# A change to a kernel

A Trainium2 kernel in raw Bass for eight cores. Each change is traced through the code before it is run; then its result is given, and at the end why.

## The inputs

The reference program's inputs, by name, type and shape, before any split over the cores:

~~~text
x: float32 [8, 1024, 128]
adj: int32 [1024, 1024]
L0_gnn_Wq: float32 [128, 128]
L0_gnn_bq: float32 [128]
L0_gnn_Wk: float32 [128, 128]
L0_gnn_bk: float32 [128]
L0_gnn_Wv: float32 [128, 128]
L0_gnn_bv: float32 [128]
L0_gnn_Wo: float32 [128, 128]
L0_gnn_bo: float32 [128]
L0_gnn_gamma: float32 [128]
L0_gnn_beta: float32 [128]
L1_gnn_W: float32 [128, 128]
L1_gnn_a: float32 [256, 1]
L2_gnn_wq: float32 [128, 128]
L2_gnn_bq: float32 [128]
L2_gnn_wk: float32 [128, 128]
L2_gnn_bk: float32 [128]
L2_gnn_wv: float32 [128, 128]
L2_gnn_bv: float32 [128]
L2_gnn_wo: float32 [128, 128]
L2_gnn_bo: float32 [128]
L3_gnn_W: float32 [8, 128, 16]
L3_gnn_a_src: float32 [8, 16]
L3_gnn_a_dst: float32 [8, 16]
L3_gnn_beta_tilde: float32 []
L3_gnn_W_out: float32 [128, 128]
~~~

## The kernel

This version passes the check below. Parts that the changes do not touch are left out, as marked.

~~~python
from contextlib import ExitStack
import numpy as np
import concourse.bass as bass
from concourse import mybir
F32 = mybir.dt.float32
F32R = mybir.dt.float32r
BF16 = mybir.dt.bfloat16
I32 = mybir.dt.int32
ACT = mybir.ActivationFunctionType
ALU = mybir.AluOpType
AX = mybir.AxisListType
P = 128
B, N, D = 8, 1024, 128
T = N // P
HALF = 512
NH = N // HALF
# ... lines 17 to 28 left out
UNITS0 = 2 * NH * T
CHUNKS0 = NH * T
# ... lines 31 to 45 left out
CHUNKS3 = H3 * T // 4
REFILL = 3
SHARED = (3, 5, 9, 12)
G0_DONE = 13
FACTORS_SPREAD = (2, 3, 0, 1, 7, 4, 5, 6)
ROW_TILE = 32
FACTORS_KEPT = (3, 7, 2, 6)
def by_gpsimd(n):
    return (2, 3) if n in SHARED else (3,)
POOL_ORDER = [(n, k) for n in range(CHUNKS3) for k in by_gpsimd(n)]
VECTOR_ORDER = [(0, 2), (1, 2), (0, 0), (0, 1), (1, 0), (1, 1)]
VECTOR_ORDER += [(n, k) for n in range(2, T - 2) for k in range(4) if k not in by_gpsimd(n)]
VECTOR_ORDER += [(n, k) for k in range(4) for n in range(T - 2, T) if k not in by_gpsimd(n)]
VECTOR_ORDER += [(T, 0), (T, 1), (T + 1, 0), (T + 1, 1), (T, 2)]
VECTOR_ORDER += [(n, k) for n in range(T + 2, CHUNKS3 - 2) for k in range(4) if k not in by_gpsimd(n)]
VECTOR_ORDER += [(n, k) for k in range(4) for n in range(CHUNKS3 - 2, CHUNKS3) if k not in by_gpsimd(n)]
def tiles_until(order, n):
    return 1 + max(at for at, (m, _) in enumerate(order) if m <= n)
WQ, WK, WV, WO = 0, 1, 2, 3
WOUT3 = 8
MATRICES = ["L0_gnn_Wq", "L0_gnn_Wk", "L0_gnn_Wv", "L0_gnn_Wo", "L2_gnn_wq", "L2_gnn_wk", "L2_gnn_wv",
            "L2_gnn_wo", "L3_gnn_W_out"]
COLS = ["L0_gnn_bq", "L0_gnn_bk", "L2_gnn_bq", "L2_gnn_bk"]
ROWS = ["L0_gnn_bv", "L0_gnn_bo", "L0_gnn_gamma", "L0_gnn_beta", "L2_gnn_bv", "L2_gnn_bo",
        "L1_gnn_a", "L3_gnn_a_src", "L3_gnn_a_dst"]
SQUARE = len(MATRICES)
# ... lines 72 to 78 stand in the diff
    "g_ready edge_ready maskN_ready v3_zero "
    "dve_link act_link pool_link "
    "k_psum q_psum k0_ready q0_ready k_hi q_hi k_split q_split stack_psum k_stacked q_stacked "
    "var_ready isd_ready h_ready hT_psum hT_ready v_psum v_ready "
    "s0_ready e0_done p0_ready z0_done pv0_done z0_read rz0_ready ctx0_read ctx0_added o0_psum o0_read "
    "d1_psum s1_psum v1_psum v1_ready z1_ready s1_shifted dm1_ready r1_ready c1_ready p1_ready n1_psum neg1_ready e1_ready "
    "s2_ready nm2_ready p2_ready t2_psum t2_even t2_odd pv2_done rz2_ready rzT2_psum rzT2_ready ctx2_ready o2_psum o2_read "
    "degree_ready degree_psum empty_ready hsum_psum "
    "d3_psum s3_psum v3_psum dmax3_ready s3_shifted r3_ready sums3_read dmaxb3_psum dm3_ready c3_ready nc3_ready "
    "r3_psum fac3_ready v3_ready "
    "p3_ready t3_ready p3_pool pv3_done o3_ready on3_psum on3_read cn3_ready cT3_psum cT3_ready o3_psum x_done")
class Links:
    def __init__(self, eng, sem):
        self.eng, self.sem, self.n = eng, sem, 0
    def __call__(self, ins):
        self.n += 1
        ins.then_inc(self.sem, 1)
        self.eng.wait_ge(self.sem, self.n)
def blocks(ap):
    return ap.rearrange("p (t d) -> p t d", d=P)
def spread(ap, n):
    return ap.unsqueeze(2).broadcast_to((ap.shape[0], ap.shape[1], n))
def repeat(ap, n):
    return ap.unsqueeze(1).broadcast_to((ap.shape[0], n, ap.shape[1]))
def build(nc, a, out):
    with ExitStack() as ctx:
# ... lines 105 to 117 left out
        rows = sb("rows", [P, A3_DST + 1, P])
# ... lines 119 to 128 left out
        xin = sb("xin", [P, N])
        xs = sb("xs", [P, N])
        hn = sb("hn", [P, N])
# ... lines 132 to 136 left out
        pT = [tA[:], tC[:], xin[:], pair[:, 0, :], pair[:, 1, :], tB[:], hn[:], hT[:]]
        mask_free = maskB[:].rearrange("p t n -> p (t n)").bitcast(F32)
        fac3 = {3: pair[:, 0, :], 7: pair[:, 1, :], 6: xin[:], 2: mask_free[:, 0:N]}
        empty_row = mask_free[0:1, N:2 * N]
        scratch = pair[:, 1, :]
        cn3 = hn[:]
# ... lines 143 to 152 left out
        tiles1 = [ring[:, i, :] for i in range(RING)] + [xin[:], vn[:]]
# ... lines 154 to 174 left out
        psum = ctx.enter_context(nc.psum_tensor("psum", [P, 3, N], F32))
        acc = ctx.enter_context(nc.psum_tensor("acc", [P, NH, HALF], F32))
        def slot0(u):
            return (u if u < O0_AT else u + 1) % 3
        slot = [psum[:, i, :] for i in range(3)]
# ... lines 180 to 185 left out
        def block_at(b):
            return slice(b * P, (b + 1) * P)
        def pieces3(k):
            return slice(PIECES3[k][0] * P, (PIECES3[k][-1] + 1) * P)
# ... lines 190 to 213 left out
        hx = hn[:]
# ... lines 215 to 217 left out
        S = {name: sem(name) for name in SIGNALS.split()}
# ... lines 219 to 222 left out
        def _(sp):
            for i in range(NH):
                cs = slice(i * HALF, (i + 1) * HALF)
                sp.dma_start(xin[:, cs], a["x"][:, cs]).then_inc(S[f"x_in{i}"], 16)
# ... lines 227 to 239 left out
            for i in range(NH):
                cs = slice(i * HALF, (i + 1) * HALF)
                sp.wait_ge(S["x_done"], i + 1)
                sp.dma_start(out[:, cs], xs[:, cs]).then_inc(S["x_stored"], 16)
            sp.wait_ge(S["x_stored"], NH * 16)
        n_weights = 16 * 4
        @block.gpsimd
        def _(pool):
            link = Links(pool, S["pool_link"])
            isds = [0]
            def inverse_deviation(i):
                ts = slice(i * T // 2, (i + 1) * T // 2)
                inverse_deviation_of(ts)
            def inverse_deviation_of(ts):
                isds[0] += 1
                pool.wait_ge(S["var_ready"], isds[0])
                link(pool.tensor_scalar(rstd[:, ts], mv[:, ts, 1], LN_EPS, None, ALU.add))
                pool.tensor_tensor(rstd[:, ts], rstd[:, ts], minus_half[:, ts],
                                   ALU.pow).then_inc(S["isd_ready"], 1)
            def inverse_sums2(b):
                us = slice(b * H0, (b + 1) * H0)
                pool.wait_ge(S["p2_ready"], (b + 1) * H0)
                link(pool.tensor_scalar(rz2[:, us], z2[:, us], 1e-30, None, ALU.max))
                link(pool.tensor_tensor(rz2[:, us], rz2[:, us], minus_one[:], ALU.pow))
                if b >= 2:
                    pool.wait_ge(S["rzT2_psum"], b - 1)
                pool.tensor_copy(rz2_of(b).rearrange("p (h d) -> p h d", d=DH0),
                                 spread(rz2[:, us], DH0)).then_inc(S["rz2_ready"], 1)
            link(pool.memset(ident[:], 0.0))
            link(pool.affine_select(out=ident[:], in_=ident[:], compare_op=ALU.not_equal, fill=1.0, base=0,
                                    pattern=[[-1, P]], channel_multiplier=1))
            pool.memset(minus_half[:], -0.5)
            pool.memset(minus_one[:], -1.0)
            pool.memset(ones[:], 1.0)
            pool.memset(onesB[:], 1.0)
            pool.memset(pick_k[:].bitcast(F32), 0.0)
            link(pool.memset(pick_q[:].bitcast(F32), 0.0))
            pool.tensor_copy(identB[:], ident[:])
            for picked, at in ((pick_k, 1), (pick_k, 3), (pick_q, 2), (pick_q, 3)):
                last = pool.tensor_copy(picked[:, :, at, :], ident[:].rearrange("p (h f) -> p h f", h=H0))
# ... lines 280 to 291 stand in the diff
                    pool.wait_ge(S["mask0_ready"], c + 1)
                if CAPPED.index(u) >= 2:
                    pool.wait_ge(S["p0_ready"], CAPPED[CAPPED.index(u) - 2] + 1)
                pool.tensor_scalar(cap(u), maskB[:, c, half * HALF:(half + 1) * HALF], E_HI, E_LO, ALU.add,
                                   ALU.max).then_inc(S["cap_ready"], 1)
            for m in range(CHUNKS0):
# ... lines 298 to 303 stand in the diff
                    half = slice(m // T * HALF, (m // T + 1) * HALF)
                    pool.wait_ge(S["ctx0_read"], m + 1)
                    if m % T > 1:
                        pool.wait_ge(S["ctx0_added"], m - m // T - 1)
                    pool.tensor_tensor(ctx0[:, half], ctx0[:, half], part0[:, m % 2, :],
                                       ALU.add).then_inc(S["ctx0_added"], 1)
            inverse_deviation(0)
            for i in range(2):
                inverse_deviation(1)
            pool.wait_ge(S["s0_ready"], UNITS0)
            pool.wait_ge(S["h_ready"], 4)
            for c in range(T):
                if c == 1:
                    for i in range(2):
                        inverse_deviation(i)
                    pool.wait_ge(S["h_ready"], 6)
                pool.wait_ge(adj_in[c % 2], 16 * (c // 2 + 1))
                pool.tensor_scalar(maskB[:, c, :], adj_stage[:, c % 2, :].bitcast(I32), 0.0, -BIG, ALU.is_equal,
                                   ALU.mult).then_inc(S["maskN_ready"], 1)
                if c == 5:
                    inverse_sums2(0)
            pool.wait_ge(S["maskN_ready"], T)
            pool.memset(v3[:], 0.0).then_inc(S["v3_zero"], 1)
            pool.tensor_tensor(blocks(xs[:]), blocks(xs[:]), repeat(rows[:, BO2, :], T),
                               ALU.add).then_inc(S["biased"], 1)
            inverse_sums2(1)
# ... lines 330 to 336 left out
            for c in range(1, T):
                into = degrees if c > 1 else mask1[:, 0, :]
                last = pool.tensor_tensor(degrees, into, mask1[:, c, :], ALU.add)
                if c < T - 1:
                    link(last)
# ... lines 342 to 345 left out
            inverse_deviation_of(slice(0, BLOCKS_IN_LOOP))
            inverse_sums2(7)
            for b in range(BLOCKS_IN_LOOP, T):
                inverse_deviation_of(slice(b, b + 1))
# ... lines 350 to 356 left out
        def _(pe):
# ... lines 358 to 366 left out
            def keep_clock(dst, products):
                for _ in range(products):
                    mm(dst, ident[:], ident[:], start=True, stop=True)
            def h_transposed(layer, i, dst):
                pe.wait_ge(S["h_ready"], 2 * layer + i + 1)
                transpose_half(dst, hx, i).then_inc(S["hT_psum"], 1)
            def piece_transposed(k):
# ... lines 374 to 376 left out
                last.then_inc(S["hT_psum"], 1)
# ... lines 378 to 383 left out
                    last = mm(dst[:, t * P:(t + 1) * P], lhs[:, t * P:(t + 1) * P], w, start=True, stop=True)
                return last
            def project_values(k):
                for i in range(2):
                    last = project_rows(acc[:].rearrange("p i c -> p (i c)"), hT, wT[:, 4 * k + WV, :], i)
                last.then_inc(S["v_psum"], 1)
            def stack_heads(i, heads=range(H0)):
                cs = slice(i * HALF, (i + 1) * HALF)
                for s in range(2 * heads[0], 2 * heads[-1] + 2):
                    h, of_q = s // 2, s % 2
                    picked, shift = ((pick_k, 1), (pick_q, 2))[of_q]
                    flat = picked[:, h, :, :].rearrange("p r f -> p (r f)")
                    parts = (k_parts, q_parts)[of_q]
                    if s < 2:
                        pe.wait_ge(S["q_split" if of_q else "k_split"], i + 1)
                    if s >= 3:
                        pe.wait_ge(S["q_stacked" if (s - 3) % 2 else "k_stacked"], stacked(i, (s - 3) // 2))
                    dst = stack_at(i, h, of_q)
                    mm(dst, flat[:, shift * DH0:shift * DH0 + P], parts[:, 0, cs], start=True, stop=False)
                    mm(dst, flat[:, 0:P], parts[:, 1, cs], start=False, stop=True).then_inc(S["stack_psum"], 1)
            def first_projections():
                for i in range(NH):
                    h_transposed(0, i, slot[2])
                pe.wait_ge(S["weights0_in"], 2 * 16)
                for i in range(NH):
                    pe.wait_ge(S["hT_ready"], i + 1)
# ... lines 410 to 416 stand in the diff
                    if i == 1:
                        stack_heads(0, range(EARLY_HEADS, H0))
                    project_T(2, slot[0], wT[:, 4 + WK, :], i).then_inc(S["k_psum"], 1)
                    project_T(2, slot[1], wT[:, 4 + WQ, :], i).then_inc(S["q_psum"], 1)
                    if i == 0:
                        keep_clock(slot[2][:, HALF:HALF + P], WARM)
                        stack_heads(0, range(EARLY_HEADS))
                project_values(1)
                stack_heads(1)
            def layer0():
                def scores(n):
                    half, c = n // T, n % T
                    cols_q = slice(half * HALF, (half + 1) * HALF)
                    if 2 * n == O0_AT + 2:
                        pe.wait_ge(S["o0_read"], 1)
                    if n >= 1:
                        pe.wait_ge(S["e0_done"], 2 * n if 2 * n == O0_AT else 2 * n - 1)
                    dst = [slot[slot0(2 * n + h // 2)][:, h % 2 * HALF:(h % 2 + 1) * HALF] for h in range(H0)]
                    for h in range(H0):
                        hs = slice(h * DH0, (h + 1) * DH0)
                        last = mm(dst[h], k0T[hs, c * P:(c + 1) * P], q0T[hs, cols_q],
                                  start=True, stop=2 * n + h // 2 in CAPPED)
                    if half == 0:
                        pe.wait_ge(S["mask0_ready"], c + 1)
                    for u in (2 * n, 2 * n + 1):
                        if u in CAPPED:
                            continue
                        for i in range(2):
                            last = mm(dst[u % 2 * 2 + i], identB[:], maskB[:, c, cols_q], start=False, stop=True)
                        last.then_inc(S["s0_ready"], 2 if u + 1 in CAPPED else 1)
                def values(m):
                    c = m % T
                    pe.wait_ge(S["p0_ready"], 2 * m + 2)
                    if m == 0:
                        pe.wait_ge(S["v_ready"], 1)
                    for k, read, done in ((1, "z0_read", "z0_done"), (0, "ctx0_read", "pv0_done")):
                        if m >= 1:
                            pe.wait_ge(S[read], m)
                        for h in range(H0):
                            lhs = vn[:, c * P + h * DH0:c * P + (h + 1) * DH0] if k == 0 else ones[:, 0:DH0]
                            last = mm(acc[h * DH0:(h + 1) * DH0, k, :], lhs,
                                      ring[:, (2 * m + h // 2) % RING, (h % 2) * HALF:(h % 2 + 1) * HALF],
# ... lines 459 to 468 stand in the diff
                        pe.wait_ge(S["e0_done"], O0_AT - 2)
# ... lines 470 to 476 stand in the diff
                    bs = slice(b * P, (b + 1) * P)
                    mm(slot[0][:, bs], ident[:], hn[:, bs], start=(b == late[0]), stop=False)
                values(CHUNKS0 - 1)
                pe.wait_ge(S["ctx0_added"], CHUNKS0 - NH - 1)
                for b in late:
                    bs = slice(b * P, (b + 1) * P)
                    mm(slot[0][:, bs], ctx0[:, bs], wT[:, WO, :], start=False, stop=False)
                pe.wait_ge(S["ctx0_read"], CHUNKS0)
                for b in late:
                    bs, of_half = slice(b * P, (b + 1) * P), slice(b * P - HALF, (b + 1) * P - HALF)
                    last = mm(slot[0][:, bs], part0[:, (CHUNKS0 - 1) % 2, of_half], wT[:, WO, :],
                              start=False, stop=(b == late[-1]))
                last.then_inc(S["o0_psum"], 1)
            def layer1():
                sums = acc[:].rearrange("p i c -> p (i c)")
                def values(i):
                    for t in range(i * T // 2, (i + 1) * T // 2):
                        last = mm(psum[:, t // 4, t % 4 * 256:t % 4 * 256 + P + 1], hT[:, t * P:(t + 1) * P], w1[:],
                                  start=True, stop=True)
                    return last
                for i in range(2):
                    h_transposed(1, i, sums)
                    if i == 0:
                        pe.wait_ge(S["amax_t"], 1)
                        nc.tensor.transpose(slot[1][0:1, 0:P], amax[:, 0:1], ident[:]).then_inc(S["amax_tr"], 1)
                        pe.wait_ge(S["wa_ready"], 1)
                    project_T(1, sums, wa1[:, 1:2].broadcast_to((P, P)), i).then_inc(S["d1_psum"], 1)
                    project_T(1, slot[2], wa1[:, 0:1].broadcast_to((P, P)), i).then_inc(S["s1_psum"], 1)
                    if i == 0:
                        pe.wait_ge(S["o0_read"], NH)
                    else:
                        pe.wait_ge(S["adjf"], 1)
                    last = values(i)
                    if i == 0:
# ... lines 511 to 513 left out
                        keep_clock(slot[1][:, HALF:HALF + P], WARM1)
                last.then_inc(S["v1_psum"], 1)
                keep_clock(acc[:, 0, 0:P], WARM1)
# ... lines 517 to 527 left out
            def layer2():
                def scores(w):
# ... lines 530 to 532 left out
                    for i in range(NH):
                        cs = slice(i * HALF, (i + 1) * HALF)
# ... lines 535 to 543 left out
                def values(blk, part):
                    if part == 0:
                        if blk >= 2:
                            pe.wait_ge(S["o2_read"], blk - 1)
                        pe.wait_ge(S["v_ready"], 2)
                        pe.wait_ge(S["t2_even"], H0 * (blk + 1))
                        pe.wait_ge(S["t2_odd"], H0 * (blk + 1))
                    for c in range(part * T // H0, (part + 1) * T // H0):
                        for h in range(H0):
                            last = mm(ctx2_at(blk)[h * DH0:(h + 1) * DH0],
                                      vn[:, c * P + h * DH0:c * P + (h + 1) * DH0],
                                      pT[(H0 * blk + h) % PT_RING][:, c * P:(c + 1) * P],
                                      start=(c == 0), stop=(c == T - 1))
                    if part == H0 - 1:
                        last.then_inc(S["pv2_done"], 1)
# ... lines 559 to 571 left out
                for w in range(UNITS2):
# ... lines 573 to 576 left out
                    if w >= VALUES_LAG + H0:
                        values((w - VALUES_LAG) // H0 - 1, (w - VALUES_LAG) % H0)
# ... lines 579 to 584 left out
                values(T - 2, H0 - 1)
                inverse_sums(T - 2)
                values(T - 1, 0)
                values(T - 1, 1)
                project(T - 2)
                values(T - 1, 2)
                inverse_sums(T - 1)
                values(T - 1, 3)
            def layer3():
# ... lines 594 to 600 left out
                def v3_rows(blocks):
                    for b in blocks:
# ... lines 603 to 610 left out
                for i in range(NH):
# ... lines 612 to 634 left out
                def row_factor(h, dst, i, group):
                    rs, cs = slice(group * ROW_TILE, (group + 1) * ROW_TILE), slice(i * HALF, (i + 1) * HALF)
# ... lines 637 to 639 left out
                def row_factors(heads, dsts):
                    for at, (h, dst) in enumerate(zip(heads, dsts)):
                        for i in range(NH):
                            last = row_factor(h, dst, i, (2 * at + i) % 4)
                        last.then_inc(S["r3_psum"], 1)
                accs = [acc[:, i, :] for i in range(NH)]
                slots = [[slot[k][:, i * HALF:(i + 1) * HALF] for i in range(NH)] for k in range(3)]
                pe.wait_ge(S["r3_ready"], NH)
# ... lines 648 to 653 left out
                for n in range(CHUNKS3):
# ... lines 655 to 663 left out
                    if c == 0:
                        if g == 0:
                            pe.wait_ge(S["fac3_ready"], 2)
                        else:
                            pe.wait_ge(S["o3_ready"], 1)
                        for i in range(NH):
                            mm(sums3[:, i * HALF:(i + 1) * HALF], sv3[0:1, g * P:(g + 1) * P],
                               empty_row[:, i * HALF:(i + 1) * HALF], start=True, stop=False)
                    pe.wait_ge(S["p3_ready"], tiles_until(VECTOR_ORDER, n))
                    pe.wait_ge(S["p3_pool"], tiles_until(POOL_ORDER, n))
                    for i in range(NH):
                        for h in range(4):
                            last = mm(sums3[32 * h:32 * h + 32, i * HALF:(i + 1) * HALF], v3[:, c, 4 * g + h, :],
                                      tile3(n, h)[:, i * HALF:(i + 1) * HALF],
                                      start=False, stop=(c == T - 1))
                        if n == CHUNKS3 - 1 and i == 0:
                            last.then_inc(S["pv3_done"], 1)
                    last.then_inc(S["pv3_done"], 1)
                for i in range(2):
                    pe.wait_ge(S["o3_ready"], i + 2)
                    transpose_half(sums3_nat[1], tC, i).then_inc(S["on3_psum"], 1)
                pe.wait_ge(S["on3_read"], 1)
                for i in range(2):
                    pe.wait_ge(S["cn3_ready"], i + 1)
                    transpose_half(slot[2], cn3, i).then_inc(S["cT3_psum"], 1)
                for i in range(2):
# ... lines 690 to 696 stand in the diff
            layer1()
            queries_keys()
            layer2()
            layer3()
        @block.scalar
        def _(act):
            link = Links(act, S["act_link"])
            go = nc.scalar.activation
            with nc.allow_non_contiguous_dma("a few columns, once"):
                act.dma_start(cols[:], a["columns"]).then_inc(S["weights0_in"], 16)
            act.add_instruction(mybir.InstLoadActFuncSet(act_func_set_id=EXP_AND_LN,
                                                         name=nc.get_next_instruction_name(),
                                                         engine=mybir.EngineType.Activation))
            def h_transposed(layer, halves=range(2), at=0):
                for i in halves:
                    act.wait_ge(S["hT_psum"], 2 * layer + i + 1)
                    cs = slice(i * HALF, (i + 1) * HALF)
                    src = acc[:, i, :] if layer == 1 else slot[at][:, cs]
                    go(hT[:, cs], src, ACT.Relu, accum_out=hsum[:, i:i + 1]).then_inc(S["hT_ready"], 1)
            def keys0(i):
                cs = slice(i * HALF, (i + 1) * HALF)
                act.wait_ge(S["k_psum"], i + 1)
                go(k0T[:, cs], first_at(i, 0), ACT.Identity, bias=cols[:, 1:2]).then_inc(S["k0_ready"], 1)
            def upper_parts(i):
                cs = slice(i * HALF, (i + 1) * HALF)
                act.wait_ge(S["k_psum"], NH + i + 1)
                go(k_parts[:, 0, cs], slot[0][:, cs], ACT.Identity, bias=cols[:, 3:4]).then_inc(S["k_hi"], 1)
                act.wait_ge(S["q_psum"], NH + i + 1)
                go(q_parts[:, 0, cs], slot[1][:, cs], ACT.Identity, bias=cols[:, 2:3]).then_inc(S["q_hi"], 1)
            def stacked_keys(i, heads=range(H0)):
                cs = slice(i * HALF, (i + 1) * HALF)
# ... lines 728 to 730 left out
            def softplus():
                act.wait_ge(S["beta_e"], 1)
                link(go(beta3[:, 1:2], beta3[:, 1:2], ACT.Exp, scale=-1.0))
# ... lines 734 to 760 left out
            def edge_powers(chunks):
                for c in chunks:
                    act.wait_ge(S["mask1_ready"], c + 1)
                    link(go(edge[:, c, :], edge[:, c, :], ACT.Ln, scale=amax[:, 3:4], bias=amax[:, 4:5]))
                    go(edge[:, c, :], edge[:, c, :], ACT.Exp, scale=beta3[:, 2:3]).then_inc(S["g_ready"], 1)
            def layer1():
# ... lines 767 to 780 left out
                def negative(i):
                    cs = slice(i * HALF, (i + 1) * HALF)
# ... lines 783 to 819 left out
            def layer3():
                for k in range(len(PIECES3)):
                    act.wait_ge(S["hT_psum"], 6 + k + 1)
# ... lines 823 to 828 left out
                for i in range(2):
                    cs = slice(i * HALF, (i + 1) * HALF)
# ... lines 831 to 842 left out
                for n in range(CHUNKS3):
                    g, c = n // T, n % T
                    for k in by_gpsimd(n):
# ... lines 846 to 851 left out
                        link(go(tile, fac3[h], ACT.Relu, bias=nc3[:, c, h:h + 1]))
# ... lines 853 to 862 left out
                for i in range(2):
                    act.wait_ge(S["pv3_done"], CHUNKS3 + i)
                    cs = slice(i * HALF, (i + 1) * HALF)
                    go(tC[:, cs], sums3[:, cs], ACT.Copy).then_inc(S["o3_ready"], 1)
                for i in range(2):
                    cs = slice(i * HALF, (i + 1) * HALF)
# ... lines 869 to 871 left out
            act.dma_start(rows[:].rearrange("p r c -> p (r c)"),
                          a["rows"].broadcast_to((P, (A3_DST + 1) * P))).then_inc(S["rows_in"], 16)
            for i in range(NH):
# ... lines 875 to 877 left out
            for i in range(NH):
# ... lines 879 to 890 left out
        def _(v):
            link = Links(v, S["dve_link"])
# ... lines 893 to 895 left out
            def block_stats(i, src):
                for t in half_blocks(i):
                    last = v.bn_stats(bnst[:, t, :], src[:, t * P:(t + 1) * P])
                link(last)
# ... lines 900 to 910 left out
            def norm_apply(i, dst, src):
                wait_for_rstd()
                for t in half_blocks(i):
                    bs = slice(t * P, (t + 1) * P)
# ... lines 915 to 917 left out
            def values(k):
                v.wait_ge(S["v_psum"], k + 1)
                if k == 0:
                    v.wait_ge(S["rows_in"], 16)
                v.tensor_tensor(blocks(vn[:]), blocks(acc[:].rearrange("p i c -> p (i c)")),
                                repeat(rows[:, (BV0, BV2)[k], :], T), ALU.add).then_inc(S["v_ready"], 1)
# ... lines 924 to 927 left out
            def queries0(i):
                cs = slice(i * HALF, (i + 1) * HALF)
                v.wait_ge(S["weights0_in"], 2 * 16)
                v.wait_ge(S["q_psum"], i + 1)
                v.tensor_scalar(q0T[:, cs], first_at(i, 1), cols[:, 0:1], None, ALU.add).then_inc(S["q0_ready"], 1)
            def lower_parts(i):
                cs = slice(i * HALF, (i + 1) * HALF)
                for parts, src, col, hi, done in ((k_parts, slot[0], 3, "k_hi", "k_split"),
                                                  (q_parts, slot[1], 2, "q_hi", "q_split")):
                    v.wait_ge(S[hi], i + 1)
                    v.scalar_tensor_tensor(out=parts[:, 1, cs], in0=src[:, cs], scalar=cols[:, col:col + 1],
                                           in1=parts[:, 0, cs].bitcast(F32), op0=ALU.add,
                                           op1=ALU.subtract).then_inc(S[done], 1)
            def stacked_queries(i, heads=range(H0)):
                cs = slice(i * HALF, (i + 1) * HALF)
# ... lines 943 to 948 left out
            def prepare_weights():
                v.wait_ge(S["weights_in"], n_weights)
                for i in range(2):
                    v.tensor_tensor(scratch[:, i * P:(i + 1) * P], w1[:, 0:P], rows[:, A1 + i, :], ALU.mult)
                    last = v.tensor_tensor(scratch[:, (2 + i) * P:(3 + i) * P], w3[:, 0:P], rows[:, A3_SRC + i, :],
                                           ALU.mult)
                link(last)
                v.tensor_reduce(wa1[:], scratch[:, 0:2 * P].rearrange("p (k o) -> p k o", k=2), AX.X, ALU.add)
                v.tensor_reduce(w3s[:], scratch[:, 2 * P:3 * P].rearrange("p (h f) -> p h f", h=H3), AX.X, ALU.add)
                link(v.tensor_reduce(w3[:, P:P + H3], scratch[:, 3 * P:4 * P].rearrange("p (h f) -> p h f", h=H3),
                                     AX.X, ALU.add))
                v.tensor_copy(w3w[:, 0, :].rearrange("p (f h) -> p f h", h=H3), repeat(w3[:, P:P + H3], DH3))
                v.tensor_copy(w3w[:, 1, :].rearrange("p (f h) -> p f h", h=H3), repeat(w3s[:], DH3))
                v.tensor_copy(w1[:, P:P + 1], wa1[:, 1:2]).then_inc(S["wa_ready"], 1)
            def softplus_start():
                link(v.tensor_scalar(beta3[:, 1:2], beta3[:, 0:1], -1.0, None, ALU.mult))
                v.tensor_scalar(beta3[:, 3:4], beta3[:, 0:1], 0.0, None, ALU.max)
                link(v.tensor_tensor(beta3[:, 1:2], beta3[:, 1:2], beta3[:, 0:1], ALU.max))
                v.sem_inc(S["beta_e"], 1)
            def softplus_end():
                v.wait_ge(S["beta_ready"], 1)
                v.tensor_tensor(beta3[:, 2:3], beta3[:, 1:2], beta3[:, 3:4], ALU.add).then_inc(S["beta_e"], 1)
            def layer0():
                def clip(u):
                    v.wait_ge(S["e0_done"], u + 1)
                    tile = ring[:, u % RING, :]
                    if u in CAPPED:
                        heads = tile.rearrange("p (h q) -> p h q", h=2)
                        v.wait_ge(S["cap_ready"], CAPPED.index(u) + 1)
                        v.scalar_tensor_tensor(out=heads, in0=heads, scalar=E_LO, in1=repeat(cap(u), 2),
# ... lines 979 to 981 left out
                def scale(m):
                    v.wait_ge(S["rz0_ready"], m + 1)
                    v.wait_ge(S["pv0_done"], m + 1)
                    half = slice(m // T * HALF, (m // T + 1) * HALF)
# ... lines 986 to 989 left out
                def residual(i):
                    cs = slice(i * HALF, (i + 1) * HALF)
                    v.wait_ge(S["biased"], 1)
                    v.wait_ge(S["o0_psum"], i + 1)
                    link(v.tensor_tensor(tA[:, cs], slot[O0_AT % 3][:, cs], hn[:, cs], ALU.add))
                    v.sem_inc(S["o0_read"], 1)
                def centre(i, src):
                    v.wait_ge(S["var_ready"], stats[0])
                    for t in half_blocks(i):
                        bs = slice(t * P, (t + 1) * P)
                        last = v.scalar_tensor_tensor(out=tA[:, bs], in0=src[:, bs], scalar=mv[:, t, 0:1],
                                                      in1=rows[:, GAMMA, :], op0=ALU.subtract, op1=ALU.mult)
                    link(last)
                def scale_and_add(i):
                    wait_for_rstd()
                    for t in half_blocks(i):
                        bs = slice(t * P, (t + 1) * P)
                        last = v.scalar_tensor_tensor(out=xs[:, bs], in0=tA[:, bs], scalar=rstd[:, t:t + 1],
                                                      in1=xin[:, bs], op0=ALU.mult, op1=ALU.add)
                    link(last)
                for n in range(CHUNKS0):
                    if n >= 2:
                        scale(n - 2)
                    if n == O0_AT // 2:
                        residual(0)
                    if n == 0:
                        for c in range(1, MASK_AHEAD):
                            layer0_mask(c)
                    if n == PREPARE_AT:
                        prepare_weights()
                        softplus_start()
                    clip(2 * n)
                    if n + MASK_AHEAD < T:
                        layer0_mask(n + MASK_AHEAD)
# ... lines 1024 to 1029 stand in the diff
                        norm_stats(0, tA)
                    if n == O0_AT // 2 + 1:
                        centre(0, tA)
                    if n == O0_AT // 2 + 2:
                        scale_and_add(0)
                    if n == EDGES_AT + T:
                        v.wait_ge(S["edge_relu"], T)
                        v.tensor_reduce(amax[:, 0:1], largest[:], AX.X, ALU.max).then_inc(S["amax_t"], 1)
                scale(CHUNKS0 - 2)
                norm_stats(0, xs)
                scale(CHUNKS0 - 1)
                norm_apply(0, hx, xs).then_inc(S["h_ready"], 1)
                v.wait_ge(S["o0_psum"], 2)
                norm_stats(1, slot[0])
                centre(1, slot[0])
                v.sem_inc(S["o0_read"], 1)
                v.wait_ge(S["amax_tr"], 1)
                v.tensor_reduce(amax[0:1, 1:2], slot[1][0:1, 0:P], AX.X, ALU.max).then_inc(S["amax_row"], 1)
                scale_and_add(1)
                norm_stats(1, xs)
                v.wait_ge(S["amax_b"], 1)
                link(v.tensor_scalar(amax[:, 2:3], slot[1][:, 0:1], 0.0, PRIOR_EPS, ALU.max, ALU.add))
                link(v.reciprocal(amax[:, 3:4], amax[:, 2:3]))
                v.tensor_scalar(amax[:, 4:5], amax[:, 3:4], PRIOR_EPS, None, ALU.mult).then_inc(S["adjf"], 1)
                v.wait_ge(S["d1_psum"], 1)
                v.tensor_reduce(dmax1[:, 0:1], acc[:, 0, :], AX.X, ALU.max)
                norm_apply(1, hx, xs).then_inc(S["h_ready"], 1)
            def layer1():
                def shift(i):
                    cs = slice(i * HALF, (i + 1) * HALF)
                    v.wait_ge(S["s1_psum"], i + 1)
                    v.tensor_scalar(tA[:, cs], slot[2][:, cs], dmax1[:, 0:1], -100.0, ALU.add,
                                    ALU.max).then_inc(S["s1_shifted"], 1)
                v.wait_ge(S["d1_psum"], 2)
                link(v.tensor_reduce(dmax1[:, 1:2], acc[:, 1, :], AX.X, ALU.max))
                link(v.tensor_tensor(dmax1[:, 0:1], dmax1[:, 0:1], dmax1[:, 1:2], ALU.max))
# ... lines 1066 to 1077 left out
                for i in range(2):
                    cs, ts = slice(i * HALF, (i + 1) * HALF), slice(i * T // 2, (i + 1) * T // 2)
                    v.wait_ge(S["n1_psum"], i + 1)
                    link(v.reciprocal(rz1[:, ts], sums1[i][:, :, P]))
                    link(v.tensor_tensor(blocks(tA[:, cs]), sums1[i][:, :, 0:P], spread(rz1[:, ts], P), ALU.mult))
                    v.tensor_scalar(tC[:, cs], tA[:, cs], 0.0, None, ALU.min).then_inc(S["neg1_ready"], 1)
                    link(v.scalar_tensor_tensor(out=tA[:, cs], in0=tA[:, cs], scalar=0.0, in1=xs[:, cs],
                                                op0=ALU.max, op1=ALU.add))
                    v.wait_ge(S["e1_ready"], i + 1)
                    link(v.scalar_tensor_tensor(out=xs[:, cs], in0=tC[:, cs], scalar=-1.0, in1=tA[:, cs],
                                                op0=ALU.add, op1=ALU.add))
                    norm_stats(i, xs)
                    if i == 1:
                        lower_parts(0)
                    norm_apply(i, hx, xs).then_inc(S["h_ready"], 1)
            def layer2():
                def row_max(w):
                    v.wait_ge(S["s2_ready"], w + 1)
                    v.wait_ge(S["maskN_ready"], w // H0 + 1)
                    if w >= RING:
                        v.wait_ge(S["t2_psum"], 2 * (w - RING + 1))
                    v.tensor_tensor_reduce(out=ring[:, w % RING, :], in0=slot[1 - w % 2], in1=maskB[:, w // H0, :],
                                           scale=-SCALE, scalar=-FLOOR, op0=ALU.add, op1=ALU.min,
                                           accum_out=nm2[:, w:w + 1]).then_inc(S["nm2_ready"], 1)
                def copy_even(w):
                    v.wait_ge(S["t2_psum"], 2 * w + 1)
                    if w >= PT_RING:
                        v.wait_ge(S["pv2_done"], (w - PT_RING) // H0 + 1)
                    v.tensor_copy(pT[w % PT_RING][:, 0:HALF], transposed_at(w)[:, 0:HALF]).then_inc(S["t2_even"], 1)
                def multiply(b):
                    v.wait_ge(S["rzT2_ready"], b + 1)
                    v.wait_ge(S["pv2_done"], b + 1)
                    v.tensor_tensor(ctx2[:, block_at(b)], ctx2_at(b), rzT2_of(b),
# ... lines 1111 to 1117 stand in the diff
                def block_variance(b):
                    v.wait_ge(S["o2_read"], b + 1)
                    link(v.bn_stats(bnst[:, b, :], xs[:, block_at(b)]))
                    return v.bn_aggr(mv[:, b, :], bnst[:, b, :])
                def variance_done(last):
                    last.then_inc(S["var_ready"], 1)
                    stats[0] += 1
                def normalised(b):
                    return v.tensor_scalar(h3[:, block_at(b)], xs[:, block_at(b)], mv[:, b, 0:1], rstd[:, b:b + 1],
                                           ALU.subtract, ALU.mult)
                for w in range(UNITS2):
                    row_max(w)
                    if w >= COPY_LAG:
                        copy_even(w - COPY_LAG)
                    for b in range(BLOCKS_IN_LOOP):
                        if w == H0 * b + MULTIPLY_AT:
                            multiply(b)
                        if w == H0 * b + ADD_AT:
                            add(b)
                        if w == H0 * b + STATS_AT:
                            block_variance(b)
                late = BLOCKS_IN_LOOP - 1
                add(late)
                variance_done(block_variance(late))
                copy_even(UNITS2 - 2)
                copy_even(UNITS2 - 1)
# ... lines 1144 to 1149 left out
                add(T - 2)
# ... lines 1151 to 1153 left out
                add(T - 1)
# ... lines 1155 to 1157 left out
            def layer3():
# ... lines 1159 to 1161 left out
                def shift(i):
                    cs = slice(i * HALF, (i + 1) * HALF)
                    v.wait_ge(S["s3_psum"], 1 if i == 0 else len(PIECES3))
                    v.tensor_scalar(tA[:, cs], slot[2][:, cs], dmax3[:, 3:4], -100.0, ALU.add,
# ... lines 1166 to 1173 left out
                link(largest3(2))
                link(v.tensor_reduce(dmax3[:, 3:4], dmax3[:, 0:3], AX.X, ALU.max))
# ... lines 1176 to 1181 left out
                link(v.tensor_copy(dmaxb3[:], acc[:, 0, 0:H3]))
                v.tensor_tensor(dm3, view[:, :, P:P + H3], repeat(dmaxb3[:], T),
# ... lines 1184 to 1195 left out
                def normalise(g, i):
                    ts = half_blocks(i)
                    ws = slice(4 * ts[0], 4 * ts[-1] + 4)
                    nat = sums3_nat[g].rearrange("p (w c) -> p w c", c=SLOT3)
                    link(v.reciprocal(rz3[:, g, ws], nat[:, ws, DH3]))
                    dst = blocks(cn3)[:, ts[0]:ts[-1] + 1, g * 64:g * 64 + 64]
# ... lines 1202 to 1204 left out
                for at, (n, k) in enumerate(VECTOR_ORDER):
                    g, c = n // T, n % T
                    h = 4 * g + k
                    if g == 0:
                        v.wait_ge(S["edge_ready"], c + 1)
                    if at >= len(ring3):
                        v.wait_ge(S["pv3_done"], VECTOR_ORDER[at - len(ring3)][0] + 1)
                    if k == 2 and n > 1:
                        v.wait_ge(S["fac3_ready"], FACTORS_KEPT.index(h) + 1)
                    elif c == 0:
                        v.wait_ge(S["r3_psum"], FACTORS_SPREAD.index(h) + 1)
                    v.scalar_tensor_tensor(out=tile3(n, k), in0=slot[k], scalar=c3[:, c, h:h + 1],
                                           in1=edge[:, c, :], op0=ALU.max, op1=ALU.mult).then_inc(S["p3_ready"], 1)
                    if (n, k) == (CHUNKS3 - 1, 1):
                        v.wait_ge(S["on3_psum"], 1)
                        link(normalise(0, None))
                        v.sem_inc(S["on3_read"], 1)
                for i in range(2):
                    v.wait_ge(S["on3_psum"], i + 2)
                    normalise(1, i).then_inc(S["cn3_ready"], 1)
                for i in range(2):
                    cs = slice(i * HALF, (i + 1) * HALF)
                    v.wait_ge(S["o3_psum"], i + 1)
                    v.tensor_tensor(xs[:, cs], xs[:, cs], slot[0][:, cs], ALU.add).then_inc(S["x_done"], 1)
            v.wait_ge(S["x_in0"], 16)
            norm_stats(0, xin)
            v.wait_ge(S["x_in1"], 16)
# ... lines 1232 to 1241 stand in the diff
            lower_parts(1)
            stacked_queries(1)
            values(1)
            layer2()
            layer3()
def lay_out(inputs):
    i = {name: np.asarray(value) for name, value in inputs.items()}
    shared = {
        "adj": i["adj"],
        "adjT": i["adj"].T,
        "matrices": np.stack([i[name].T for name in MATRICES], axis=1),
        "columns": np.stack([i[name] for name in COLS], axis=1),
        "rows": np.concatenate([i[name].reshape(1, -1) for name in ROWS], axis=1),
        "L1_gnn_W": i["L1_gnn_W"],
        "L3_gnn_W": i["L3_gnn_W"].transpose(1, 0, 2).reshape(D, D),
        "L3_gnn_beta_tilde": i["L3_gnn_beta_tilde"].reshape(1, 1),
    }
    shared = {name: np.ascontiguousarray(value) for name, value in shared.items()}
    return [{**shared, "x": np.ascontiguousarray(x.reshape(T, P, D).transpose(1, 0, 2).reshape(P, N))} for x in i["x"]]
def kernel(**inputs):
    import concourse.bacc as bacc
    from concourse.bass_utils import run_bass_kernel_spmd
    per_core = lay_out(inputs)
    nc = bacc.Bacc("TRN2", target_bir_lowering=False, num_devices=1)
    aps = {name: nc.dram_tensor(f"in_{name}", value.shape, mybir.dt.from_np(value.dtype), kind="ExternalInput").ap()
           for name, value in per_core[0].items()}
# ... lines 1268 to 1273 left out
~~~

## The check

Each version is built for the chip and then run in the instruction-level simulator with its race detector on. The run must end, and the outputs must be finite and agree with the reference within bounds. A version can fail by a data race, a semaphore race, a deadlock, NaN or inf, wrong values, a read of memory that it has not written, or a refusal by the build. The simulator fills memory that was never written with NaN and refuses most reads of bytes that still belong to an earlier tile.

## Change 1, to the kernel above

~~~diff
--- before.py
+++ after.py
@@ -72,7 +72,7 @@
 BV0, BO0, GAMMA, BETA, BV2, BO2, A1, _, A3_SRC, A3_DST = range(10)
 SIGNALS = (
     "x_in0 x_in1 weights0_in weights_in rows_in x_stored "
-    "consts biased "
+    "consts h_relu biased "
     "mask0_ready edge_relu amax_t cap_ready mask1_ready "
     "amax_tr amax_row amax_b adjf "
     "beta_e beta_ready wa_ready "
@@ -280,12 +280,11 @@
             last.then_inc(S["consts"], 1)
             for i in range(2):
                 inverse_deviation(i)
-            pool.wait_ge(S["hT_psum"], 2)
-            link(pool.tensor_scalar(hn[:], hn[:], 0.0, None, ALU.max))
-            pool.wait_ge(S["rows_in"], 16)
-            pool.tensor_tensor(blocks(hn[:]), blocks(hn[:]), repeat(rows[:, BO0, :], T), ALU.add)
-            pool.tensor_tensor(blocks(xin[:]), blocks(xin[:]), repeat(rows[:, BETA, :], T),
-                               ALU.add).then_inc(S["biased"], 1)
+            def biases(i):
+                cs = slice(i * HALF, (i + 1) * HALF)
+                pool.tensor_tensor(blocks(hn[:, cs]), blocks(hn[:, cs]), repeat(rows[:, BO0, :], T // 2), ALU.add)
+                pool.tensor_tensor(blocks(xin[:, cs]), blocks(xin[:, cs]), repeat(rows[:, BETA, :], T // 2),
+                                   ALU.add).then_inc(S["biased"], 1)
             def upper_bound(u):
                 half, c = u // 2 // T, u // 2 % T
                 if half == 0:
@@ -298,6 +297,12 @@
                 for u in (2 * m + 4, 2 * m + 5):
                     if u in CAPPED:
                         upper_bound(u)
+                if m == 1:
+                    pool.wait_ge(S["h_relu"], 1)
+                    pool.wait_ge(S["rows_in"], 16)
+                    biases(0)
+                if m == T:
+                    biases(1)
                 if m == O0_AT // 2 - 1:
                     inverse_deviation(0)
                 if m % T and m < CHUNKS0 - 1:
@@ -410,7 +415,6 @@
                     for k, (w, done) in enumerate(((WK, "k_psum"), (WQ, "q_psum"))):
                         mm(first_at(i, k), wT[:, w, :], hT[:, i * HALF:(i + 1) * HALF],
                            start=True, stop=True).then_inc(S[done], 1)
-                project_values(0)
             def queries_keys():
                 for i in range(NH):
                     h_transposed(2, i, slot[2])
@@ -459,10 +463,12 @@
                                       start=True, stop=True)
                         last.then_inc(S[done], 1)
                 for n in range(CHUNKS0):
-                    if n < NH:
-                        pe.wait_ge(S["k0_ready"], n + 1)
-                        pe.wait_ge(S["q0_ready"], n + 1)
+                    if n % (T // 2) == 0 and n <= T:
+                        pe.wait_ge(S["k0_ready"], min(n // (T // 2) + 1, NH))
+                        pe.wait_ge(S["q0_ready"], n // T + 1)
                     scores(n)
+                    if n == 0:
+                        project_values(0)
                     if 2 * n + 2 == O0_AT:
                         pe.wait_ge(S["ctx0_added"], T - 1)
                         pe.wait_ge(S["ctx0_read"], T)
@@ -470,7 +476,7 @@
                         project_rows(slot[O0_AT % 3], ctx0, wT[:, WO, :], 0).then_inc(S["o0_psum"], 1)
                     if n:
                         values(n - 1)
-                pe.wait_ge(S["biased"], 1)
+                pe.wait_ge(S["biased"], 2)
                 pe.wait_ge(S["e0_done"], UNITS0 - 2)
                 late = range(T // 2, T)
                 for b in late:
@@ -690,7 +696,7 @@
                     pe.wait_ge(S["cT3_ready"], i + 1)
                     project_rows(slot[0], tA, wT[:, WOUT3, :], i).then_inc(S["o3_psum"], 1)
             pe.wait_ge(S["consts"], 1)
-            keep_clock(slot[0][:, 0:P], 14)
+            keep_clock(slot[0][:, 0:P], 9)
             first_projections()
             layer0()
             pe.wait_ge(S["weights_in"], n_weights)
@@ -1024,6 +1030,8 @@
                     if EDGES_AT <= n < EDGES_AT + T:
                         edges_as_floats(n - EDGES_AT)
                     clip(2 * n + 1)
+                    if n == 0:
+                        values(0)
                     if n == PREPARE_AT + 2:
                         softplus_end()
                     if n == O0_AT // 2:
@@ -1111,7 +1119,7 @@
                                     ALU.mult).then_inc(S["ctx2_ready"], 1)
                 def add(b):
                     if b == 0:
-                        v.wait_ge(S["biased"], 2)
+                        v.wait_ge(S["biased"], 3)
                     v.wait_ge(S["o2_psum"], b + 1)
                     v.tensor_tensor(xs[:, block_at(b)], xs[:, block_at(b)], o2_at(b),
                                     ALU.add).then_inc(S["o2_read"], 1)
@@ -1232,10 +1240,11 @@
             norm_stats(1, xin)
             norm_apply(0, hx, xin).then_inc(S["h_ready"], 1)
             norm_apply(1, hx, xin).then_inc(S["h_ready"], 1)
+            v.wait_ge(S["hT_psum"], 2)
+            v.tensor_scalar(hn[:], hn[:], 0.0, None, ALU.max).then_inc(S["h_relu"], 1)
             queries0(0)
             layer0_mask(0)
             queries0(1)
-            values(0)
             layer0()
             layer1()
             stacked_queries(0)
~~~

### Trace

**Step 1. Hunks in order.**
- SIGNALS gains `h_relu`, one more semaphore.
- GpSimd: the ReLU of `hn` and the whole-width adds leave the front. `biases(i)` adds `BO0` to a half of `hn` and `BETA` to a half of `xin`, then increments `biased`.
- GpSimd loop: `biases(0)` at m == 1 behind `h_relu` and `rows_in`; `biases(1)` at m == T.
- PE: `project_values(0)` (both `acc` banks) leaves `first_projections`.
- PE layer0: the `k0_ready`/`q0_ready` waits move from n = 0, 1 to n = 0, 4, 8. `project_values(0)` follows `scores(0)`.
- PE: `biased` goes from 1 to 2 before the late blocks.
- PE: `keep_clock` drops from 14 to 9 products.
- Vector: `values(0)` moves behind `clip(1)` at n == 0.
- Vector `add(0)`: `biased` goes from 2 to 3.
- Vector: ReLU of `hn` behind `hT_psum` 2, increments `h_relu`; `values(0)` leaves the front.

**Step 2. ReLU on Vector.** `norm_apply(0/1, hx, xin)` writes `hn`, the PE transposes it, and `hT_psum` reaches 2 after both transposes. `v.wait_ge(S["hT_psum"], 2)` therefore puts the in-place ReLU after the PE's reads, and, through `h_ready`, after Vector's own writes. The operands are one SBUF input and an SBUF output, which Vector allows. Of Vector's signals the transposes wait only on `h_ready` 1 and 2, which come earlier on the Vector queue, so this wait cannot block itself.

**Step 3. GpSimd biases.** Each half is 512 columns, viewed as 4 blocks of 128; `repeat(rows[:, BO0, :], T // 2)` is also 4 × 128. Both operands are in SBUF. `h_relu` 1 orders the `hn` read after Vector's write. It also orders the `xin` write after Vector's `norm_stats` and `norm_apply` reads, whose results had to reach `h_ready`. `rows_in` 16 covers `rows`.

**Step 4. Counts of `biased`.** `biases(0)` gives 1, `biases(1)` gives 2, and the later `xs` add gives 3. Is half 0 enough for `residual(0)`? It waits for 1 and reads `hn[:, cs]` with i = 0, and `scale_and_add(0)` reads `xin` blocks of half 0. The late identity products read `hn` blocks 4 to 7 and wait for 2. `scale_and_add(1)` comes after `o0_psum` 2, which follows that wait. `add(0)` asks for 3. All five readers agree with the new numbers.

**Step 5. Can the GpSimd waits close a loop?** At m = 1, `h_relu` comes from Vector before layer0, and `rows_in` from a DMA. At m = 8 `biases(1)` waits for nothing itself. The PE's wait for 2 is after n = 15, when GpSimd has only the `ctx0_read` values of earlier chunks to await. Progress is not blocked.

**Step 6. Moved values.** The PE issues `scores(0)`, then `project_values(0)`, giving `v_psum` 1. Vector at n = 0 runs the masks of `range(1, MASK_AHEAD)`, `clip(0)`, one more mask, `clip(1)`, then `values(0)`, giving `v_ready` 1. Does `clip(1)` need anything from the PE beyond `scores(0)`? It needs `e0_done` 2, from unit 1, which `scores(0)` supplies. The PE's `values(0)` overwrites `acc` only after `pe.wait_ge(S["v_ready"], 1)`, so Vector's read of `acc` is finished. `hT` still holds layer 0's data then. This order works.

**Step 7. The removed waits: data first.** The condition `n % (T // 2) == 0 and n <= T` holds for n = 0, 4, 8. It asks for (k0, q0) = (1, 1), (2, 1), (2, 2). Keys of half 1 are first used at c = 4, queries of half 1 at n = 8. As reads of `k0T` and `q0T`, the waits suffice.

**Step 8. The removed waits: which PSUM banks did they guard?** The definition of `first_at` is left out, so its position is derived from the printed code.
- `psum` has 3 × 1024 fp32 = 6 banks and `acc` has 2, which fills all 8.
- In the passing code `project_values(0)` follows the projections with no printed wait and overwrites both `acc` banks. `project_rows` takes no layer or count; part of its body is unseen. The projections read later by `keys0(1)` and `queries0(1)` thus cannot lie in `acc`.
- In the passing code `scores(0)` waits for `k0_ready` 1 and `q0_ready` 1 only before its four key-query products, which write slots `slot0(0)` = 0 and `slot0(1)` = 1, four banks. The half-1 projections cannot lie there either.
- What remains is slot 2, free once `hT_ready` is 2, which the PE awaits before it issues the half-1 projections.
So `first_at(1, 0)` and `first_at(1, 1)` are the two banks of slot 2.

**Step 9. Who reuses slot 2 first?** `scores(1)` has units 2 and 3. `O0_AT` is well above 2, since `2 * n + 2 == O0_AT` comes with a wait for `ctx0_read` 8. Hence `slot0(2)` = 2, and `dst[0]`, `dst[1]` are both banks of slot 2, written with `start=True`. The passing code waited here for `k0_ready` 2 and `q0_ready` 2. The new code at n = 1 waits only `e0_done` ≥ 2·1 − 1 = 1.

**Step 10. Does `e0_done` 1 imply that `queries0(1)` has read slot 2?** ScalarE's exponential of unit 0 needs `s0_ready` 1. That increment sits on a PE product after `q0_ready` 1 and `mask0_ready` 1. On Vector the order is `queries0(0)`, `layer0_mask(0)`, `queries0(1)`. Both signals are raised before `queries0(1)`, so the chain ends one instruction short of it. The wait `mask0_ready` 2 inside `scores(1)` comes after its four key-query products, too late to guard the write. `values(0)`, with its `p0_ready` and `v_ready` waits, comes after `scores(1)`. `project_values(0)` waits for nothing from Vector. The ScalarE body of layer0 is left out, but a wait on `q0_ready` there would have no evident use. No printed line orders Vector's read of `first_at(1, 1)` before the PE's overwrite.

**Step 11. Timing against ordering.** `queries0(1)` would usually finish while the PE adds the mask and ScalarE does the exponential. That is luck rather than order: the Trainium skill, on the PSUM buffer, requires semaphore guarding by bank and quadrant between engines, reads and writes alike. For `keys0(1)`, ScalarE's own queue probably puts it before the exponential of unit 0; those lines are left out.

**Step 12. The rest.** `keep_clock` writes slot 0 before everything else on the PE; fewer products alter only time. One more semaphore name has one increment and one wait. Neither gives a failure.

**Step 13. Weighing.** Biases, counts and moved values hold together. The lost `q0_ready` 2 wait before `scores(1)` leaves a write-after-read on a bank of slot 2 unordered, and a race detector that follows semaphores should report it whatever the timing. The doubt lies in the unseen `first_at` and ScalarE lines, though the passing code leaves slot 2 as the only fitting place. The forecast is a data race in PSUM between `queries0(1)` and `scores(1)`.

Verdict before the run: it fails with a data race (chance of passing: 20 in 100).

### Result

The version failed with a data race.

~~~text
PsumBankConflict: PSUM bank conflict (core 0): PE WRITE(psum) and the earlier DVE READ(psum) both use PSUM bank 5, partitions 0-31, and nothing orders them: the earlier instruction is DVE instruction #28 and engine PE is only synchronized with DVE instructions through #27.
Prior Instruction I-2616 : DVE TensorScalarPtr wait:S[q_psum]>=2 out=[dt.float32@kq0_set+1536:[[2048, 128], [1, 512]]] in=[dt.float32@psum_set+2560:[[3072, 128], [1, 512]], dt.float32@cols_set:[[4, 128], [1, 1]]] op0=AluOpType.add reverse0=False op1=AluOpType.bypass reverse1=False apply_transpose=False is_tensor_scalar_addr=False is_scalar_tensor_tensor=False is_tensor_tensor_scan=False negate_second_output=False  update:S[q0_ready]++1
Current Instruction I-403 :  PE Matmult out=[dt.float32@psum_set+2560:[[3072, 128], [1, 512]]] in=[dt.float32@kq0_set+66560:[[2048, 32], [1, 512]], dt.float32@kq0_set+65664:[[2048, 32], [1, 128]]] start_tensor_calc=True stop_tensor_calc=False tile_size=(32, 128) tile_position=(32, 0) 
~~~

## Trying a fix

Steps 9 and 10 found it: I-403 is the `h = 1` product of `scores(1)`, writing bank 5; I-2616 is `queries0(1)`, DVE instruction #28, raising `q0_ready` to 2. PE is synchronized only through #27. The repair awaits 2 at `n == 1`, before that write.

~~~diff
--- before.py
+++ after.py
@@ -464,7 +464,8 @@
                         last.then_inc(S[done], 1)
                 for n in range(CHUNKS0):
-                    if n % (T // 2) == 0 and n <= T:
-                        pe.wait_ge(S["k0_ready"], min(n // (T // 2) + 1, NH))
-                        pe.wait_ge(S["q0_ready"], n // T + 1)
+                    if n % (T // 2) == 0 and n < T:
+                        pe.wait_ge(S["k0_ready"], n // (T // 2) + 1)
+                    if n < NH:
+                        pe.wait_ge(S["q0_ready"], n + 1)
                     scores(n)
                     if n == 0:
~~~

The wait for `q0_ready` 2 orders `queries0(1)` before every write of `scores(1)` and cannot block, since that read needs only earlier projections. The key wait stays at n = 4: the `h = 0` product writes bank 4 before I-403 and drew no report, so `keys0(1)` is likely ordered through ScalarE's queue and `e0_done`. The remaining risk is a second fault further on, in the moved values or split biases, hidden by this early stop. Chance of passing: 85 in 100.

The patched version passed the check.

The pass confirms that the `q0_ready` wait at `n == 1` closes the reported race; the patched version was not run on a chip. It cures the fault and gives up only the freedom to start `scores(1)` before `queries0(1)` has ended. Keeping the `k0_ready` 2 wait at n = 4 rests on left-out ScalarE lines: the pass shows that `keys0(1)` is ordered before the overwrite, but not by which lines. No other printed place needs mending.

## Why change 1 failed

The rule comes from the message and the Trainium skill's PSUM page: two engines on one bank and quadrant need a semaphore between them. In the passing kernel `pe.wait_ge(S["q0_ready"], n + 1)` at n = 1 gave that order. A chip does not arbitrate: an overlap raises a collision and spoils the read, and an earlier PE write destroys the queries. Harm would depend on timing.

The trace in hindsight. The forecast was right. Step 10 decided it, resting on steps 8 and 9, and these hold. The "only" in step 5 is too strong: in the same loop `upper_bound` also has waits for `mask0_ready` and `p0_ready`, and `inverse_deviation(0)` waits for `var_ready`. The patched run ended, so none of them closed a loop. Step 8 derived the place of `first_at(1, 1)` by exclusion because the definition is left out; the message confirms it. Steps 10 and 11 rested on unseen ScalarE lines for the exponential. The message settles the Vector half. For `keys0(1)`, the patched version passes without `k0_ready` 2 before `scores(1)`, so another chain orders that read, likely ScalarE's own queue and `e0_done`, as step 11 supposed.

To carry over. When a wait is moved to the first read of the data it announces, check whether the old place also guarded the reuse of the PSUM bank from which that data was evacuated, and follow the remaining waits to the exact instruction that reads the bank.
